# A change to a kernel

A Trainium2 kernel in raw Bass. Each change is traced through the code before it is run; then its result is given, and at the end why.

## The inputs

From the reference program:

~~~python
kernel_name = 'mk_conv_attn_hybrid_d2_conv_nchw512_r4_2ff3ba'
~~~

The reference program's inputs, by name, type and shape:

~~~text
x: float32 [16, 128, 32, 32]
L0_conv_width: float32 []
L0_conv_damp: float32 []
L1_attn_W_q: float32 [128, 128]
L1_attn_W_k: float32 [128, 128]
L1_attn_W_v: float32 [128, 128]
L1_attn_W_out: float32 [128, 128]
L1_ffn_gfc1_w: float32 [128, 128]
L1_ffn_gfc1_b: float32 [128]
L1_ffn_gfc2_w: float32 [8, 128]
L1_ffn_gfc2_b: float32 [8]
L1_ffn_W1: float32 [512, 128]
L1_ffn_b1: float32 [512]
L1_ffn_W2: float32 [128, 512]
L1_ffn_b2: float32 [128]
L1_ffn_ln_g: float32 [128]
L1_ffn_ln_b: float32 [128]
L1_ffn_tv_W1: float32 [8, 512, 128]
L1_ffn_tv_b1: float32 [8, 512]
L1_ffn_tv_W2: float32 [8, 128, 512]
L1_ffn_tv_b2: float32 [8, 128]
L1_ffn_tv_ln_g: float32 [8, 128]
L1_ffn_tv_ln_b: float32 [8, 128]
~~~

## The kernel

This version passes the check below. Parts that the changes do not touch are left out, as marked.

~~~python
from contextlib import ExitStack
import numpy as np
import concourse.bass as bass
from concourse import mybir
F32 = mybir.dt.float32
F16 = mybir.dt.float16
BF16 = mybir.dt.bfloat16
ALU = mybir.AluOpType
ACT = mybir.ActivationFunctionType
AX = mybir.AxisListType
B, C, T = 16, 128, 1024
P = 128
TILES = T // P
NT = B * TILES
HALF = 4
NHALF = NT // HALF
NH, DH = 8, 16
VW = DH + 1
NP = NH // 2
F, E = 512, 8
FC = F // P
# ... lines 22 to 26 left out
NG = B // GB
FI = P // E
FO = F // FI
DO = C // FI
BW = F * C // P
# ... lines 32 to 48 stand in the diff
                    ("hidden_2", 0), ("hidden_hi_2", 0), ("finish", 3)]
FFN_VECTOR_ORDER = [("copy_z", 0), ("stats", 2), ("hidden_lo_0", 1), ("hidden_lo_2", 1), ("add_up", 3),
                    ("mean_var", 2), ("add_eps", 2), ("hidden_hi_1", 0), ("copy_w2", 0), ("shift", 2),
                    ("hidden_hi_3", 0), ("hidden_lo_1", 0), ("hidden_lo_3", 0)]
FFN_GPSIMD_ORDER = [("rsqrt", 2), ("gain", 2)]
def before(stage, other):
    names = [name for name, _ in TENSOR_ORDER]
    skew = dict(TENSOR_ORDER)
    return skew[other] - skew[stage] + (0 if names.index(other) < names.index(stage) else 1)
_COLS = [("cas", P), ("ident", P), ("maskneg", P), ("blk", 2 * VW), ("delta", FI), ("delta2", FI),
         ("onehot", B), ("pos", 1), ("fmask", 1), ("nodc", 1), ("lncoef", P), ("mhalf", HALF)]
# ... lines 60 to 92 left out
def build(nc, d):
    top = ExitStack()
    with top:
        def sb(ctx, name, shape, dt=F32):
            return ctx.enter_context(nc.sbuf_tensor(name, shape, dt))
        def sem(name):
            return top.enter_context(nc.semaphore(name))
        kc = sb(top, "consts", [P, NCONST])
        identb = sb(top, "ident_bf16", [P, P], BF16)
        identh = sb(top, "ident_f16", [P, P], F16)
# ... lines 103 to 130 left out
        s_const = sem("const_loaded")
        s_scal = sem("scalars_loaded")
        s_wts = sem("square_weights_loaded")
        s_small = sem("small_weights_loaded")
        NSMALL = 16 * (1 + 8 + 2 + E)
        s_inv = sem("inverse_ready")
        s_wtr = sem("weights_turned")
        s_wtc = sem("turned_weights_copied")
        x_loaded = [sem(f"x_loaded_{i}") for i in range(2)]
        ones_set = sem("ones_set")
        t1_stored = [sem(f"t1_stored_{i}") for i in range(TILES // 2)]
        ln_done, g2_ready = sem("merged_ln_done"), sem("gate2_ready")
        s_base = sem("base_weights_loaded")
        s_bhi = sem("base_hi_ready")
        s_blo = sem("base_lo_ready")
        base_stored = sem("base_parts_stored")
        base_placed = sem("base_rows_placed")
        s_dch = sem("setup_vector_chain")
        s_ach = sem("setup_scalar_chain")
        s_pch = sem("setup_tensor_chain")
        s_gch = sem("setup_gpsimd_chain")
        early = ExitStack()
        with ExitStack() as su:
            xf = sb(early, "x_f32", [P, 2, HALF * P])
            pk = sb(early, "qk_parts", [P, 4, 2, NH, 4 * DH], F16)
            vp = sb(early, "v_parts", [P, 8, NH, 2 * DH + 1], F16)
            sone = sb(early, "state_ones", [P, NP, 2 * VW])
            yt = sb(early, "t1", [P, TILES, C])
# ... lines 159 to 162 left out
            bwh = sb(early, "base_ffn_hi", [P, 2, BW], F16)
            bwl = sb(early, "base_ffn_lo", [P, 2, BW], F16)
# ... lines 165 to 172 left out
            pa = su.enter_context(nc.psum_tensor("setup_psum", [P, 8, 512], F32))
            SQ = ["L1_attn_W_q", "L1_attn_W_k", "L1_attn_W_v", "L1_attn_W_out", "L1_ffn_gfc1_w"]
            with nc.Block() as block:
                @block.sync
                def _(sp):
                    sp.dma_start(kc[:, :], d["consts"]).then_inc(s_const, 16)
                    sp.dma_start(wid[:, :], d["L0_conv_width"].partition_broadcast(P)).then_inc(s_scal, 16)
                    sp.dma_start(dmp[:, :], d["L0_conv_damp"].partition_broadcast(P)).then_inc(s_scal, 16)
                    for i, name in enumerate(SQ):
                        sp.dma_start(wsq[:, i, :], d[name]).then_inc(s_wts, 16)
# ... lines 183 to 185 left out
                    for i, name in enumerate(("W1", "W2")):
                        flat = d["L1_ffn_" + name].rearrange("a b -> (a b)").rearrange("(p w) -> p w", p=P)
                        sp.dma_start(bw[:, i, :], flat).then_inc(s_base, 16)
# ... lines 189 to 241 left out
                def _(pool):
# ... lines 243 to 245 left out
                    for pair in range(TILES // 2):
                        nc.gpsimd.memset(yt[:, 2 * pair, 0:1], 0.0).then_inc(t1_stored[pair], 16)
                    nc.gpsimd.memset(sone[:, :, :], 1.0)
                    nc.gpsimd.memset(pk[:, :, :, :, :], 0.0)
                    nc.gpsimd.memset(vp[:, :, :, DH:DH + 1], VS).then_inc(ones_set, 1)
                @block.scalar
                def _(act):
# ... lines 253 to 255 left out
                    nc.scalar.activation(bwh[:, :, :], bw[:, :, :], ACT.Copy, scale=WS).then_inc(s_bhi, 1)
                @block.tensor
                def _(pe):
# ... lines 259 to 262 left out
                    for i in range(5):
                        last = nc.tensor.transpose(pa[:, 2 + i // 4, (i % 4) * 128:(i % 4) * 128 + 128], wsq[:, i, :],
                                                   ident)
                    last.then_inc(s_wtr, 1)
# ... lines 267 to 273 left out
        with early, ExitStack() as pa_:
            xh = sb(pa_, "x_hi", [P, 2, HALF * P], F16)
            xl = sb(pa_, "x_lo", [P, 2, HALF * P], F16)
            eq = sb(pa_, "exp_qk", [P, 4, 2 * C])
            rq = sb(pa_, "relu_qk", [P, 4, 2 * C])
            qk = sb(pa_, "qk_f32", [P, 4, 2 * C])
            qkT = sb(pa_, "qkT_parts", [P, 4, 2, NP, P], F16)
            ah = sb(pa_, "scores_hi", [P, 2, NH * P], F16)
            al = sb(pa_, "scores_lo", [P, 2, NH * P], F16)
            sm = sb(pa_, "state_f32", [P, 2, NP, 2 * VW])
            sp2 = sb(pa_, "state_parts", [P, 4, 2, NP, 2 * VW], F16)
            o_ = sb(pa_, "attn_out", [P, 2, C])
            oT = sb(pa_, "attn_outT", [P, 2, C])
            z_ = sb(pa_, "z", [P, 2, C])
            st = sb(pa_, "stats1", [P, 4, 16])
            st2 = sb(pa_, "stats2", [P, 4, 16])
            dn = sb(pa_, "denominators", [P, 2, 2, NH])
            gjunk = sb(pa_, "gate_hidden", [P, P])
# ... lines 292 to 298 stand in the diff
            p_m2 = pa_.enter_context(nc.psum_tensor("p_m2", [P, 512], F32))
# ... lines 300 to 315 stand in the diff
                    eng.wait_ge(s, value)
            def batch(stages, b, old=True, new=True):
                for slot in range(TILES):
                    for k, stage_ in stages:
                        t = slot - k
                        if t >= 0 and new:
                            stage_(b, t)
                        elif t < 0 and old:
                            stage_(b - 1, t + TILES)
            def run(eng, order, stages):
                stages = [(skew, stages[name]) for name, skew in order]
                batch(stages, 0, old=False)
                with eng.Fori(1, B) as b:
                    batch(stages, b)
                batch(stages, B, new=False)
            def cap(n):
                return min(n, NT) if isinstance(n, int) else n
# ... lines 333 to 361 stand in the diff
                        sp.dma_start(dst[0:E, :], d["L1_ffn_" + tvn]).then_inc(s_small, 16)
                        sp.dma_start(dst[E:E + 1, :], d["L1_ffn_" + base].unsqueeze(0)).then_inc(s_small, 16)
                    sp.dma_start(gf1b[:, :], d["L1_ffn_gfc1_b"].unsqueeze(1)).then_inc(s_small, 16)
                    sp.dma_start(gf2b[:, :], d["L1_ffn_gfc2_b"].unsqueeze(1)).then_inc(s_small, 16)
# ... lines 366 to 387 stand in the diff
                def _(pe):
                    mm = nc.tensor.matmul
                    banks = [{"conv": (bn1,), "out_project": (t1_ready,), "gate": (gate_ready,)},
                             {"turn_out": (oT_ready,), "turn_z": (zhi_ready, zlo_ready)}]
                    def bank_read(stage, n):
                        uses = [u for u in banks if stage in u][0]
                        order = [name for name, _ in TENSOR_ORDER if name in uses]
                        previous = order[order.index(stage) - 1]
                        assert TILES - dict(TENSOR_ORDER)[stage] - before(stage, previous) + 1 > 0
                        if isinstance(n, int):
# ... lines 398 to 403 left out
                    def conv(b, t):
                        n = TILES * b + t
                        hf, j = t // HALF, t % HALF
                        if j % 2 == 0:
                            pe.wait_ge(xh_ready, TILES // 2 * b + t // 2 + 1)
                            pe.wait_ge(xl_ready, TILES // 2 * b + t // 2 + 1)
# ... lines 410 to 414 left out
                    def project(b, t):
                        n = TILES * b + t
                        hf, j = t // HALF, t % HALF
                        if j % 2 == 0:
                            pe.wait_ge(xh_ready, TILES // 2 * b + t // 2 + 1)
                            pe.wait_ge(xl_ready, TILES // 2 * b + t // 2 + 1)
                        at_least(pe, exp_ready, n)
                        at_least(pe, relu_ready, n)
                        at_least(pe, vlo_ready, n)
# ... lines 424 to 426 left out
                        mm(p_in[:, :], xl[:, hf, cols], wh[:, C:4 * C], start=False, stop=True).then_inc(in_done, 1)
                    def state(b, t):
                        if t == TILES - 1:
# ... lines 430 to 436 stand in the diff
                            pe.wait_ge(ones_set, 1)
                        at_least(pe, sm_ready, (TILES - 1) * b + t)
                        for a in range(NP):
                            kk = pk[:, t % 4, 1, 2 * a:2 * a + 2, :].rearrange("p h c -> p (h c)")
                            mm(sbank[:, a, :], kk, vp[:, t, 2 * a:2 * a + 2, 0:VW],
                               start=(t == 0 and a == 0), stop=False, skip_group_check=True)
                            last = mm(sbank[:, a, :].rearrange("p (h w) -> p h w", w=VW)[:, :, 0:DH], kk,
# ... lines 444 to 464 stand in the diff
                            mm(bank, identb[:, :], maskb[:, :].unsqueeze(1).broadcast_to([P, NP, P]),
                               start=True, stop=False, skip_group_check=True)
                            for a in range(NP):
                                last = mm(bank[:, a * P:(a + 1) * P],
                                          qkT[r:r + 64, t % 4, 1, a, :], qkT[r:r + 64, t % 4, 0, a, :],
                                          start=False, stop=True, skip_group_check=True)
                            last.then_inc(sc_done[eo], 1)
                        return stage_
                    def values(b, t):
# ... lines 474 to 478 left out
                        if t:
                            pe.wait_ge(sp_ready, (TILES - 1) * b + t)
                        for h in range(NH):
# ... lines 482 to 487 left out
                            last = mm(num[:, h, :], lo, vp[:, t, h, 0:VW], start=False, stop=True,
                                      skip_group_check=True)
                        if t:
                            for a in range(NP):
                                for part in range(2):
                                    last = mm(p_o[:, 2 * VW * a:2 * VW * (a + 1)], qkT[:, t % 4, 0, a, :],
                                              sp2[:, (t - 1) % 4, part, a, :], start=False, stop=True,
                                              skip_group_check=True)
                        last.then_inc(av_done, 1)
                    def turn_out(b, t):
# ... lines 498 to 511 left out
                    def turn_z(b, t):
                        n = TILES * b + t
                        pe.wait_ge(z_ready, n + 1)
                        bank_read("turn_z", n)
                        nc.tensor.transpose(p_m2[:, P:2 * P], z_[:, t % 2, :], ident).then_inc(zt_done, 1)
                    def gate(b, t):
                        n = TILES * b + t
                        pe.wait_ge(zhi_ready, n + 1)
                        pe.wait_ge(zlo_ready, n + 1)
                        bank_read("gate", n)
                        g = p_m1[:, P:2 * P]
                        hi, lo = zh[:, bass.ds(n * P, P)], zl[:, bass.ds(n * P, P)]
                        mm(g, gfh[:, :], hi, start=True, stop=False)
# ... lines 525 to 531 stand in the diff
                    pe.wait_ge(exp_ready, NT)
                    pe.wait_ge(relu_ready, NT)
                    pe.wait_ge(vlo_ready, NT)
                    pe.wait_ge(s_small, NSMALL)
# ... lines 536 to 540 left out
                def _(act):
                    def split_x(b, t):
# ... lines 543 to 550 left out
                        nc.scalar.activation(xh[:, hf, cols], xf[:, hf, cols], ACT.Copy).then_inc(xh_ready, 1)
                    def tv_hi(b, t):
                        if t:
                            return
                        act.wait_ge(ones_set, 1)
# ... lines 556 to 558 left out
                    def read_t1(b, t):
# ... lines 560 to 564 left out
                        nc.scalar.activation(yt[:, t, :], p_m1[:, 0:P], ACT.Copy, scale=1.0 / WSI).then_inc(t1_ready, 1)
                    def v_hi(b, t):
# ... lines 567 to 570 left out
                        nc.scalar.activation(vp[:, t, :, 0:DH],
                                             p_in[:, 2 * C:3 * C].rearrange("p (h i) -> p h i", i=DH),
                                             ACT.Copy, scale=st[:, t % 4, 8:9]).then_inc(vhi_ready, 1)
                    def exp_qk(b, t):
# ... lines 575 to 580 left out
                    def relu_qk(b, t):
# ... lines 582 to 584 left out
                        at_least(act, qk_ready, n - 3)
                        nc.scalar.activation(rq[:, t % 4, :], p_in[:, 0:2 * C], ACT.Relu, scale=st[:, t % 4, 8:9])\
                            .then_inc(relu_ready, 1)
                    def copy_out(b, t):
                        n = TILES * b + t
# ... lines 590 to 602 stand in the diff
                            at_least(act, av_done, n - 1)
                            act.wait_ge(sc_done[eo], n + 1)
                            cols = slice(eo * 512, (eo + 1) * 512)
                            nc.scalar.activation(ah[:, t % 2, cols], p_a[:, cols], ACT.Relu).then_inc(ahi_ready[eo], 1)
                        return stage_
                    def z_hi(b, t):
                        n = TILES * b + t
                        act.wait_ge(ones_set, 1)
                        act.wait_ge(zt_done, n + 1)
                        nc.scalar.activation(zh[:, bass.ds(n * P, P)], p_m2[:, P:2 * P], ACT.Copy).then_inc(zhi_ready, 1)
                    def gate_relu(b, t):
                        n = TILES * b + t
                        if isinstance(n, int) and n == 0:
                            act.wait_ge(s_small, NSMALL)
                        act.wait_ge(ones_set, 1)
                        act.wait_ge(gt_done, n + 1)
# ... lines 619 to 625 stand in the diff
                def _(dve):
                    def stats1(b, t):
                        n = TILES * b + t
                        dve.wait_ge(conv_done, n + 1)
                        nc.vector.bn_stats(st[:, t % 4, 0:6], p_m1[:, 2 * P:3 * P]).then_inc(bn1, 1)
                    def mean_var1(b, t):
                        n = TILES * b + t
                        dve.wait_ge(ones_set, 1)
                        dve.wait_ge(bn1, n + 1)
                        nc.vector.bn_aggr(st[:, t % 4, 6:8], st[:, t % 4, 0:6]).then_inc(mv1, 1)
                    def tv_lo(b, t):
# ... lines 637 to 640 left out
                        nc.vector.scalar_tensor_tensor(tv[1][:, :, cols], tvs[:, :, :], WS, tv[0][:, :, cols],
                                                       ALU.mult, ALU.subtract).then_inc(tv_split, 1)
# ... lines 643 to 647 left out
                    def eps2(b, t):
                        n = TILES * b + t
                        dve.wait_ge(mv2, n + 1)
                        nc.vector.tensor_scalar(st2[:, t % 4, 9:10], st2[:, t % 4, 7:8], EPS, None, ALU.add)\
                            .then_inc(ve2, 1)
                    def v_lo(b, t):
# ... lines 654 to 657 left out
                        nc.vector.scalar_tensor_tensor(
                            vp[:, t, :, VW:VW + DH], p_in[:, 2 * C:3 * C].rearrange("p (h i) -> p h i", i=DH),
                            st[:, t % 4, 8:9], vp[:, t, :, 0:DH], ALU.mult, ALU.subtract).then_inc(vlo_ready, 1)
                    def make_qk(b, t):
                        n = TILES * b + t
                        dve.wait_ge(exp_ready, n + 1)
                        dve.wait_ge(relu_ready, n + 1)
# ... lines 665 to 680 stand in the diff
                        m = (TILES - 1) * b + t
                        dve.wait_ge(su_done, m + 1)
                        at_least(dve, sp_ready, m if t == 0 else m - 1)
                        nc.vector.tensor_tensor(sm[:, t % 2, :, :], sbank,
                                                kcol("blk").unsqueeze(1).broadcast_to([P, NP, 2 * VW]), ALU.mult)\
                            .then_inc(sm_ready, 1)
                    def scores_lo(eo):
                        def stage_(b, t):
                            n = TILES * b + t
                            at_least(dve, av_done, n - 1)
                            dve.wait_ge(ahi_ready[eo], n + 1)
                            cols = slice(eo * 512, (eo + 1) * 512)
                            nc.vector.scalar_tensor_tensor(al[:, t % 2, cols], p_a[:, cols], 0.0, ah[:, t % 2, cols],
                                                           ALU.max, ALU.subtract).then_inc(alo_ready[eo], 1)
                        return stage_
                    def denominator(b, t):
                        n = TILES * b + t
                        dve.wait_ge(av_done, n + 1)
# ... lines 699 to 711 left out
                    def stats2(b, t):
                        n = TILES * b + t
                        dve.wait_ge(t1_ready, n + 1)
                        nc.vector.bn_stats(st2[:, t % 4, 0:6], yt[:, t, :]).then_inc(bn2, 1)
                    def mean_var2(b, t):
                        n = TILES * b + t
                        dve.wait_ge(ones_set, 1)
                        dve.wait_ge(bn2, n + 1)
                        nc.vector.bn_aggr(st2[:, t % 4, 6:8], st2[:, t % 4, 0:6]).then_inc(mv2, 1)
                    def z_lo(b, t):
                        n = TILES * b + t
                        dve.wait_ge(zhi_ready, n + 1)
                        cols = bass.ds(n * P, P)
                        nc.vector.tensor_tensor(zl[:, cols], p_m2[:, P:2 * P], zh[:, cols], ALU.subtract)\
                            .then_inc(zlo_ready, 1)
                    dve.wait_ge(s_bhi, 1)
# ... lines 728 to 734 stand in the diff
                        "z_lo": z_lo})
                    dve.wait_ge(ln_done, 1)
                    nc.vector.tensor_copy(gf2T[:, :], p_in[:, 0:E]).then_inc(g2_ready, 1)
                    nc.vector.tensor_copy(lng[:, :], p_in[:, C:2 * C])
                    nc.vector.tensor_copy(lnb[:, :], p_in[:, 2 * C:2 * C + 1])
                    dve.wait_ge(g2_ready, 1)
                    nc.vector.tensor_copy(gf2rep[:, :, :], gf2T[:, :].unsqueeze(2).broadcast_to([P, E, FI]))
                @block.gpsimd
                def _(pool):
                    mhalf = kc[:, COL["mhalf"][0]:COL["mhalf"][0] + 1]
                    def rsqrt1(b, t):
                        n = TILES * b + t
                        s = st[:, t % 4, :]
                        pool.wait_ge(ve1, n + 1)
                        nc.gpsimd.tensor_tensor(s[:, 8:9], s[:, 9:10], mhalf, ALU.pow).then_inc(rstd1, 1)
                    def rsqrt2(b, t):
                        n = TILES * b + t
# ... lines 752 to 760 stand in the diff
                            last = nc.gpsimd.tensor_tensor(lo, src, pk[:, t % 4, w, :, 0:DH], ALU.subtract)
                        last.then_inc(lo_ready, 1)
                    def state_hi(b, t):
                        if t == TILES - 1:
                            return
                        m = (TILES - 1) * b + t
                        pool.wait_ge(sm_ready, m + 1)
                        at_least(pool, av_done, TILES * b + t - 2)
                        nc.gpsimd.tensor_tensor(sp2[:, t % 4, 0, :, :], sm[:, t % 2, :, :], sone[:, :, :], ALU.mult)\
                            .then_inc(sh_ready, 1)
                    def state_lo(b, t):
                        if t == TILES - 1:
                            return
                        pool.wait_ge(sh_ready, (TILES - 1) * b + t + 1)
                        nc.gpsimd.tensor_tensor(sp2[:, t % 4, 1, :, :], sm[:, t % 2, :, :], sp2[:, t % 4, 0, :, :],
                                                ALU.subtract).then_inc(sp_ready, 1)
                    def split_x(b, t):
                        if t % 2:
                            return
                        hf, j = t // HALF, t % HALF
                        cols = slice(j * P, (j + 2) * P)
# ... lines 782 to 805 stand in the diff
            gsum = sb(pb, "gate_hidden_batch_sums", [P, B])
            gbf = sb(pb, "gate_blocks_f32", [P, B, FI])
            gbh = sb(pb, "gate_blocks_hi", [P, B, FI], F16)
            gbl = sb(pb, "gate_blocks_lo", [P, B, FI], F16)
            b1m = sb(pb, "merged_b1", [P, FC, B])
            b1s = sb(pb, "merged_b1_of_batch", [P, 2, FC])
            b2s = sb(pb, "merged_b2_rows", [64, C], F16)
            b2f = sb(pb, "merged_b2_f32", [B, C])
            wm1 = [sb(pb, f"merged_W1_{s}", [P, GB * F], F16) for s in ("hi", "lo")]
            wm2 = [sb(pb, f"merged_W2_{s}", [P, FC, GB * C], F16) for s in ("hi", "lo")]
# ... lines 816 to 827 left out
            ps = pb.enter_context(nc.psum_tensor("psb", [P, 8, 512], F32))
            (b1_ready, gs_ready, g_done, g9r, b12_done, b_chain, gb_ready, mg_done, mhi_ready, mlo_ready,
             z_copied, w2_copied, f2_done, fbn, fmv, fve, frs, fsh, n_ready, gain_ready, v_ready,
             t_done, ob_ready) = [sem(s) for s in (
# ... lines 832 to 834 left out
            up_done, h_ready, hhi_ready, hlo_ready = [[sem(f"{s}_{c}") for c in range(FC)] for s in
                                                      ("up_done", "h_ready", "hhi_ready", "hlo_ready")]
            b2_cleared = sem("b2_rows_cleared")
            t1_loaded = [sem(f"t1_loaded_{i}") for i in range(2)]
            out_stored = [sem(f"out_stored_{i}") for i in range(2)]
            NB_ = 16
            NQ = 2 * GB
            def at_least(eng, s, value):
                if not isinstance(value, int) or value > 0:
                    eng.wait_ge(s, value)
            HB = 4
            MERGE_PARTS = [range(0, 7), range(7, 12), range(12, NB_)]
            def run(eng, g, order, stages, merge_next=None):
                stages = [(skew, stages[name]) for name, skew in order]
                for slot in range(HB):
                    for k, stage_ in stages:
                        if slot >= k:
                            stage_(g, 0, slot - k)
                with eng.Fori(1, NQ // HB) as pair:
                    for slot in range(HB):
                        for k, stage_ in stages:
                            stage_(g, pair + (slot - k) // HB, (slot - k) % HB)
                for slot in range(NQ, NQ + HB - 1):
                    for k, stage_ in stages:
                        if slot - k < NQ:
                            stage_(g, (slot - k) // HB, (slot - k) % HB)
                    if merge_next and g + 1 < NG:
                        merge_next(g + 1, MERGE_PARTS[slot - NQ])
            def merged_views(kind, i, part):
                src = ps[:, i % 4, :].rearrange("p (j m) -> p m j", j=4)
                if kind == 0:
                    dst = wm1[part][:, :].rearrange("p (m o) -> p m o", o=FO)[:, :, 4 * i:4 * i + 4]
                else:
                    dst = wm2[part][:, i // 2, :].rearrange("p (m o) -> p m o", o=DO)
                    dst = dst[:, :, 4 * (i % 2):4 * (i % 2) + 4]
                return src, dst
            with nc.Block() as block:
                @block.sync
                def _(sp):
                    def load(g, bl, hf):
                        q = NQ * g + 2 * bl + hf
                        if not (isinstance(bl, int) and bl == 0):
                            sp.wait_ge(v_ready, q - 1)
                        sp.dma_start(t1b[:, hf, :, :].rearrange("p a c -> p (a c)"), d["t1"][bass.ds(q * P, P), :])\
                            .then_inc(t1_loaded[hf], 16)
                    def store(g, bl, hf):
                        b = GB * g + bl
                        sp.wait_ge(ob_ready, 2 * b + hf + 1)
                        sp.dma_start(d["out"][bass.ds(b * P, P), hf * 512:(hf + 1) * 512], ob[:, hf, :])\
                            .then_inc(out_stored[hf], 16)
                    for g in range(NG):
                        if g:
                            sp.wait_ge(v_ready, NQ * g)
# ... lines 888 to 895 left out
                    sp.wait_ge(out_stored[0], 16 * (B + 1))
                    sp.wait_ge(out_stored[1], 16 * (B + 1))
                @block.tensor
                def _(pe):
# ... lines 900 to 902 left out
                    mm(ps[0:E, 5, 0:B], gf2T[:, :], gsum[:, :], start=True, stop=True).then_inc(g_done, 1)
                    def merge_biases():
# ... lines 905 to 908 left out
                        mm(ps[0:B, 7, 0:C], g9[:, :], t9b2[:, :], start=True, stop=True).then_inc(b12_done, 1)
                    def merge(g, banks_):
                        for k in banks_:
# ... lines 912 to 917 left out
                            for j in range(4):
# ... lines 919 to 930 left out
                                last = mm(o, base[:, c0:c0 + P], delta2h[:, :, :].rearrange("p b i -> p (b i)"),
                                          start=False, stop=True)
                            last.then_inc(mg_done, 1)
# ... lines 934 to 944 left out
                    def down(j):
                        def stage_(g, pair, h):
# ... lines 947 to 956 left out
                            for c in range(FC):
# ... lines 958 to 962 left out
                                last = mm(o, lo, w2b[:, bb, 0, c, :], start=False, stop=(c == FC - 1))
                            if j == HALF - 1:
                                last.then_inc(f2_done, 1)
                        return stage_
                    def turn(g, pair, h):
                        q, hf = NQ * g + HB * pair + h, h % 2
                        pe.wait_ge(v_ready, q + 1)
                        at_least(pe, ob_ready, q)
                        for j in range(HALF):
                            last = nc.tensor.transpose(ps[:, 6 + hf, j * P:(j + 1) * P], rn[:, hf, j, :], ident)
                        last.then_inc(t_done, 1)
# ... lines 974 to 984 left out
                def _(act):
                    def merged_hi(g, banks_):
                        for k in banks_:
# ... lines 988 to 993 left out
                            src, dst = merged_views(kind, i, 0)
                            nc.scalar.activation(dst, src, ACT.Copy).then_inc(mhi_ready, 1)
# ... lines 996 to 1015 left out
                    def normalise(g, pair, h):
                        q, hf = NQ * g + HB * pair + h, h % 2
                        act.wait_ge(fsh, q + 1)
                        at_least(act, t_done, q - 1)
                        for j in range(HALF):
                            last = nc.scalar.activation(rn[:, hf, j, :], ps[:, 4 + hf, j * P:(j + 1) * P], ACT.Identity,
                                                        bias=rr[:, hf, 1, j:j + 1], scale=rr[:, hf, 0, j:j + 1])
                        last.then_inc(n_ready, 1)
# ... lines 1024 to 1036 left out
                def _(dve):
# ... lines 1038 to 1052 left out
                    nc.vector.tensor_tensor(gbl[:, :, :], gbf[:, :, :], gbh[:, :, :], ALU.subtract).then_inc(gb_ready, 1)
# ... lines 1054 to 1060 left out
                    def merged_lo(g, banks_):
                        for k in banks_:
                            kind, i = k // 8, k % 8
                            dve.wait_ge(mhi_ready, NB_ * g + k + 1)
                            src, hi = merged_views(kind, i, 0)
                            _, lo = merged_views(kind, i, 1)
                            nc.vector.tensor_tensor(lo, src, hi, ALU.subtract).then_inc(mlo_ready, 1)
                    def copy_z(g, pair, h):
# ... lines 1069 to 1074 left out
                        for part, src in enumerate((zh, zl)):
                            last = nc.vector.tensor_copy(zs[:, hf, part, :], src[:, bass.ds(q * HALF * P, HALF * P)])
                        last.then_inc(z_copied, 1)
                    def copy_w2(g, pair, h):
# ... lines 1079 to 1084 left out
                        for part in range(2):
                            last = nc.vector.tensor_copy(w2b[:, bb, part, :, :], wm2[part][:, :, bass.ds(bl * C, C)])
# ... lines 1087 to 1102 left out
                    def stats(g, pair, h):
                        q, hf = NQ * g + HB * pair + h, h % 2
                        dve.wait_ge(f2_done, q + 1)
                        for j in range(HALF):
                            last = nc.vector.bn_stats(rs[:, hf, j, :], ps[:, 4 + hf, j * P:(j + 1) * P])
                        last.then_inc(fbn, 1)
                    def mean_var(g, pair, h):
# ... lines 1110 to 1112 left out
                        for j in range(HALF):
                            last = nc.vector.bn_aggr(rmv[:, hf, j, :], rs[:, hf, j, :])
# ... lines 1115 to 1162 left out
def kernel(**inputs):
# ... lines 1164 to 1175 left out
    for name, a in arrays.items():
        aps[name[3:]] = nc.dram_tensor(name, a.shape, mybir.dt.from_np(a.dtype), kind="ExternalInput").ap()
    aps["t1"] = nc.dram_tensor("t1_rows", (NHALF * P, HALF * C), F32, kind="Internal").ap()
    aps["base_parts"] = nc.dram_tensor("base_parts", (2, 2, P, BW), F16, kind="Internal").ap()
    aps["out"] = nc.dram_tensor("out_0", (B * C, T), F32, kind="ExternalOutput").ap()
# ... lines 1181 to 1183 left out
~~~

## The check

Each version is built for the chip and then run in the instruction-level simulator with its race detector on. The run must end, and the outputs must be finite and agree with the reference within bounds. A version can fail by a data race, a semaphore race, a deadlock, NaN or inf, wrong values, a read of memory that it has not written, or a refusal by the build. The simulator fills memory that was never written with NaN and refuses most reads of bytes that still belong to an earlier tile. The race detector takes semaphore waits and drains, with what follows from them, as order. Queue order serves between TensorE's matmuls and transposes, except in the row-tile case below; on another engine it does not order a compute instruction's write after an earlier compute instruction's read, whatever the distance. It also counts as data races, when nothing orders them, two engines on one PSUM bank and 32-partition quadrant, reads included; two matmuls from different row tiles of one tiling mode into one bank and quadrant; and two Pool instructions in which different Q7 cores both read or both write the same 16 partitions, the cores being counted from each operand's start partition. A wait on an engine's compute instruction covers its earlier compute instructions. Most reads of SBUF or PSUM bytes last written under another tensor's name are refused, padding included.

## Change 1, to the kernel above

~~~diff
--- before.py
+++ after.py
@@ -32,17 +32,18 @@
 TVW = FO * C // B
 EPS = 1e-5
 BIG = -1.0e30
-TENSOR_ORDER = [("scores_0", 3), ("scores_1", 3), ("turn", 2), ("turn_out", 5), ("conv", 0), ("values", 4),
+TENSOR_ORDER = [("scores_0", 3), ("scores_1", 3), ("turn_out", 5), ("conv", 0), ("values", 4),
                 ("gate", 8), ("turn_z", 7), ("project", 0), ("state", 1), ("out_project", 5)]
 SCALAR_ORDER = [("split_x", 0), ("z_hi", 8), ("exp_qk", 1), ("relu_qk", 1), ("read_t1", 6), ("tv_hi", 0),
-                ("v_hi", 1), ("scores_hi_0", 3), ("scores_hi_1", 3), ("copy_out", 5), ("copy_qk", 2),
+                ("v_hi", 1), ("scores_hi_0", 3), ("scores_hi_1", 3), ("copy_out", 5), ("q_hi", 1),
                 ("gate_relu", 8)]
 VECTOR_ORDER = [("denominator", 5), ("read_state", 2), ("invert", 5), ("z_lo", 8), ("divide", 5),
-                ("make_qk", 1), ("stats2", 6), ("qk_hi", 1), ("stats1", 0), ("mean_var2", 6), ("tv_lo", 0),
+                ("make_qk", 1), ("normalise", 7), ("stats2", 6), ("stats1", 0), ("mean_var2", 6), ("tv_lo", 0),
                 ("v_lo", 1), ("mean_var1", 0), ("eps1", 0), ("eps2", 6), ("scores_lo_0", 3),
                 ("scores_lo_1", 3)]
-GPSIMD_ORDER = [("rsqrt2", 7), ("split_x", 0), ("state_hi", 2), ("normalise", 7), ("state_lo", 2),
-                ("qk_lo", 1), ("rsqrt1", 0), ("centre", 6)]
+GPSIMD_ORDER = [("rsqrt2", 7), ("split_x", 0), ("state_hi", 2), ("state_lo", 2),
+                ("k_hi", 1), ("qk_lo", 1), ("rsqrt1", 0)]
+SYNC_ORDER = [("load_x", 3), ("load_tv", 3), ("store", 7), ("turn", 2)]
 FFN_TENSOR_ORDER = [("up_0", 0), ("up_3", 0), ("up_1", 0), ("down_0", 1), ("down_1", 1), ("down_2", 1),
                     ("down_3", 1), ("up_2", 0), ("turn", 3)]
 FFN_SCALAR_ORDER = [("hidden_3", 0), ("hidden_1", 0), ("hidden_hi_0", 0), ("hidden_0", 0), ("normalise", 2),
@@ -292,7 +293,6 @@
             tvs = sb(pa_, "tv_share", [P, 2, TVW])
             p_in = pa_.enter_context(nc.psum_tensor("p_in", [P, 3 * C], F32))
             p_m1 = pa_.enter_context(nc.psum_tensor("p_m1", [P, 512], F32))
-            p_tr = pa_.enter_context(nc.psum_tensor("p_tr", [P, 2, NP, P], F16))
             p_a = pa_.enter_context(nc.psum_tensor("p_a", [P, NH * P], F32))
             p_o = pa_.enter_context(nc.psum_tensor("p_o", [P, 512], F32))
             p_s = pa_.enter_context(nc.psum_tensor("p_s", [P, 512], F32))
@@ -300,16 +300,17 @@
             num = p_o[:, 0:NH * VW].rearrange("p (h w) -> p h w", w=VW)
             sbank = p_s[:, 0:NP * 2 * VW].rearrange("p (a w) -> p a w", w=2 * VW)
             (xh_ready, xl_ready, conv_done, in_done, bn1, mv1, ve1, rstd1, vhi_ready, exp_ready, relu_ready, vlo_ready,
-             qk_ready, hi_ready, lo_ready, tr_done, qkT_ready, su_done, sm_ready, sh_ready, sp_ready,
+             qk_ready, qhi_ready, khi_ready, lo_ready, su_done, sm_ready, sh_ready, sp_ready,
              av_done, den1, den2, o_ready, ot_done, oT_ready, wo_done,
-             t1_ready, bn2, mv2, ve2, rstd2, zc_ready, z_ready, zt_done, zhi_ready, zlo_ready, gt_done, gate_ready) = [
+             t1_ready, bn2, mv2, ve2, rstd2, z_ready, zt_done, zhi_ready, zlo_ready, gt_done, gate_ready) = [
                 sem(s) for s in (
                     "xh_ready xl_ready conv_done in_done bn1 mv1 ve1 rstd1 vhi_ready exp_ready relu_ready vlo_ready "
-                    "qk_ready hi_ready lo_ready tr_done qkT_ready su_done sm_ready sh_ready sp_ready "
+                    "qk_ready qhi_ready khi_ready lo_ready su_done sm_ready sh_ready sp_ready "
                     "av_done den1 den2 o_ready ot_done oT_ready wo_done "
-                    "t1_ready bn2 mv2 ve2 rstd2 zc_ready z_ready zt_done zhi_ready zlo_ready gt_done gate_ready").split()]
+                    "t1_ready bn2 mv2 ve2 rstd2 z_ready zt_done zhi_ready zlo_ready gt_done gate_ready").split()]
             sc_done, ahi_ready, alo_ready = [[sem(f"{name}_{eo}") for eo in range(2)] for name in
                                              ("sc_done", "ahi_ready", "alo_ready")]
+            qk_turned = [sem(f"qk_turned_{i}") for i in range(4)]
             tv_loaded, tv_hi_ready, tv_split = sem("tv_loaded"), sem("tv_hi_ready"), sem("tv_split")
             def at_least(eng, s, value):
                 if not isinstance(value, int) or value > 0:
@@ -333,29 +334,43 @@
             with nc.Block() as block:
                 @block.sync
                 def _(sp):
-                    def load(b, hf):
-                        q = 2 * b + hf
-                        at_least(sp, xh_ready, 2 * (q - 1))
-                        at_least(sp, xl_ready, 2 * (q - 1))
-                        sp.dma_start(xf[:, hf, :], d["x"][bass.ds(b * P, P), hf * HALF * P:(hf + 1) * HALF * P])\
+                    def load_x(b, t):
+                        if t % HALF:
+                            return
+                        hf = t // HALF
+                        sp.wait_ge(ones_set, 1)
+                        sp.wait_ge(xl_ready, TILES // 2 * b + 2 * (hf + 1))
+                        sp.dma_start(xf[:, hf, :], d["x"][bass.ds((b + 1) * P, P), hf * HALF * P:(hf + 1) * HALF * P])\
                             .then_inc(x_loaded[hf], 16)
-                    def load_tv(b):
-                        if not isinstance(b, int):
-                            sp.wait_ge(tv_split, b)
+                    def turn(b, t):
+                        n = TILES * b + t
+                        parts = n + 1 if isinstance(n, int) else sp.to_reg(n + 1)
+                        sp.wait_ge(ones_set, 1)
+                        sp.wait_ge(lo_ready, parts)
+                        sp.dma_start_transpose(qkT[:, t % 4, :, :, :].rearrange("p w a c -> p (w a) c"),
+                                               pk[:, t % 4, :, :, :].rearrange("p w h c -> p (w h c)"))\
+                            .then_inc(qk_turned[t % 4], 16)
+                    def load_tv(b, t):
+                        if t != 1:
+                            return
+                        sp.wait_ge(ones_set, 1)
+                        sp.wait_ge(tv_split, b + 1)
+                        tv_rows(b + 1)
+                    def tv_rows(b):
                         for i, src in enumerate((d["L1_ffn_tv_W1"].rearrange("e (i o) d -> (e i) (o d)", i=FI),
                                                  d["L1_ffn_tv_W2"].rearrange("e (i o) f -> (e i) (o f)", i=FI))):
                             sp.dma_start(tvs[:, i, :], src[:, bass.ds(b * TVW, TVW)]).then_inc(tv_loaded, 16)
-                    def store(b, pair):
+                    def store(b, t):
+                        if t % 2 == 0:
+                            return
+                        pair = t // 2
                         hf, i = pair // 2, pair % 2
+                        sp.wait_ge(ones_set, 1)
                         sp.wait_ge(t1_ready, TILES * b + 2 * (pair + 1))
                         sp.dma_start(d["t1"][bass.ds((2 * b + hf) * P, P), 2 * C * i:2 * C * (i + 1)],
                                      yt[:, 2 * pair:2 * pair + 2, :].rearrange("p a c -> p (a c)"))\
                             .then_inc(t1_stored[pair], 16)
-                    load_tv(0)
-                    for part, (done, src) in enumerate(((s_bhi, bwh), (s_blo, bwl))):
-                        sp.wait_ge(done, 1)
-                        sp.dma_start(d["base_parts"][part].rearrange("i p w -> p i w"), src[:, :, :])\
-                            .then_inc(base_stored, 16)
+                    tv_rows(0)
                     sp.dma_start(g2n[:, :], d["L1_ffn_gfc2_w"]).then_inc(s_small, 16)
                     for dst, tvn, base in ((l9g, "tv_ln_g", "ln_g"), (l9b, "tv_ln_b", "ln_b"),
                                            (t9b1, "tv_b1", "b1"), (t9b2, "tv_b2", "b2")):
@@ -366,22 +381,25 @@
                     for e in range(E):
                         sp.dma_start(gf2brep[e * FI:(e + 1) * FI, :],
                                      d["L1_ffn_gfc2_b"][e:e + 1].partition_broadcast(FI)).then_inc(s_small, 16)
+                    stages = [(skew, {"load_x": load_x, "load_tv": load_tv, "store": store, "turn": turn}[name])
+                              for name, skew in SYNC_ORDER]
+                    no_loads = [(skew, {"store": store, "turn": turn}[name])
+                                for name, skew in SYNC_ORDER if not name.startswith("load")]
+                    batch(stages, 0, old=False)
+                    for part, (done, src) in enumerate(((s_bhi, bwh), (s_blo, bwl))):
+                        sp.wait_ge(done, 1)
+                        sp.dma_start(d["base_parts"][part].rearrange("i p w -> p i w"), src[:, :, :])\
+                            .then_inc(base_stored, 16)
                     sp.wait_ge(base_stored, 32)
                     for i, rows in enumerate((w1s, w2s)):
                         for part in range(2):
                             sp.dma_start(rows[part * FI:(part + 1) * FI, :],
                                          d["base_parts"][part, i].rearrange("(a r) w -> a (r w)", a=FI))\
                                 .then_inc(base_placed, 16)
-                    with sp.Fori(1, B) as b:
-                        load(b, 0)
-                        load_tv(b)
-                        store(b - 1, 0)
-                        store(b - 1, 1)
-                        load(b, 1)
-                        store(b - 1, 2)
-                        store(b - 1, 3)
-                    for pair in range(TILES // 2):
-                        store(B - 1, pair)
+                    with sp.Fori(1, B - 1) as b:
+                        batch(stages, b)
+                    batch(no_loads, B - 1)
+                    batch(no_loads, B, new=False)
                     for pair in range(TILES // 2):
                         sp.wait_ge(t1_stored[pair], 16 * (B + 1))
                 @block.tensor
@@ -430,7 +448,7 @@
                             return
                         n = TILES * b + t
                         pe.wait_ge(lo_ready, n + 1)
-                        pe.wait_ge(hi_ready, n + 1)
+                        pe.wait_ge(khi_ready, n + 1)
                         pe.wait_ge(vlo_ready, n + 1)
                         pe.wait_ge(vhi_ready, n + 1)
                         if n == 0 if isinstance(n, int) else False:
@@ -444,21 +462,10 @@
                                       vp[:, t, 2 * a:2 * a + 2, VW:VW + DH],
                                       start=False, stop=True, skip_group_check=True)
                         last.then_inc(su_done, 1)
-                    def turn(b, t):
-                        n = TILES * b + t
-                        pe.wait_ge(lo_ready, n + 1)
-                        pe.wait_ge(hi_ready, n + 1)
-                        at_least(pe, qkT_ready, n)
-                        for w in range(2):
-                            for a in range(NP):
-                                last = nc.tensor.transpose(
-                                    p_tr[:, w, a, :], pk[:, t % 4, w, 2 * a:2 * a + 2, :].rearrange("p h c -> p (h c)"),
-                                    identh[:, :])
-                        last.then_inc(tr_done, 1)
                     def scores(eo):
                         def stage_(b, t):
                             n = TILES * b + t
-                            pe.wait_ge(qkT_ready, n + 1)
+                            pe.wait_ge(qk_turned[t % 4], 32 * b + 16 * (t // 4 + 1))
                             at_least(pe, ahi_ready[eo], n)
                             at_least(pe, alo_ready[eo], n)
                             bank, r = p_a[:, eo * 512:(eo + 1) * 512], 64 * eo
@@ -525,7 +532,7 @@
                         mm(g, gfl[:, :], hi, start=False, stop=False)
                         mm(g, gfh[:, :], lo, start=False, stop=True).then_inc(gt_done, 1)
                     pe.wait_ge(ones_set, 1)
-                    run(pe, TENSOR_ORDER, {"conv": conv, "project": project, "state": state, "turn": turn,
+                    run(pe, TENSOR_ORDER, {"conv": conv, "project": project, "state": state,
                         "scores_0": scores(0), "scores_1": scores(1),
                         "values": values, "turn_out": turn_out, "out_project": out_project, "turn_z": turn_z,
                         "gate": gate})
@@ -590,13 +597,14 @@
                         act.wait_ge(ot_done, n + 1)
                         at_least(act, wo_done, n - 1)
                         nc.scalar.activation(oT[:, t % 2, :], p_m2[:, 0:P], ACT.Copy).then_inc(oT_ready, 1)
-                    def copy_qk(b, t):
-                        n = TILES * b + t
-                        act.wait_ge(tr_done, n + 1)
+                    def q_hi(b, t):
+                        n = TILES * b + t
+                        act.wait_ge(qk_ready, n + 1)
                         at_least(act, av_done, n - 3)
-                        nc.scalar.activation(qkT[:, t % 4, :, :, :].rearrange("p w a c -> p (w a c)"),
-                                             p_tr[:, :, :, :].rearrange("p w a c -> p (w a c)"), ACT.Copy)\
-                            .then_inc(qkT_ready, 1)
+                        src = qk[:, t % 4, 0:C].rearrange("p (h i) -> p h i", i=DH)
+                        dst = pk[:, t % 4, 0, :, :].rearrange("p h (a b i) -> p h a b i", a=2, b=2)[:, :, :, 0, :]
+                        nc.scalar.activation(dst, src.unsqueeze(2).broadcast_to([P, NH, 2, DH]), ACT.Copy)\
+                            .then_inc(qhi_ready, 1)
                     def scores_hi(eo):
                         def stage_(b, t):
                             n = TILES * b + t
@@ -619,7 +627,7 @@
                         nc.scalar.activation(gjunk[:, :], p_m1[:, P:2 * P], ACT.Relu, bias=gf1b[:, 0:1], scale=1.0 / WS,
                                              accum_out=ghs[:, bass.ds(n, 1)]).then_inc(gate_ready, 1)
                     run(act, SCALAR_ORDER, {"tv_hi": tv_hi, "split_x": split_x, "read_t1": read_t1, "v_hi": v_hi,
-                        "exp_qk": exp_qk, "relu_qk": relu_qk, "copy_qk": copy_qk,
+                        "exp_qk": exp_qk, "relu_qk": relu_qk, "q_hi": q_hi,
                         "scores_hi_0": scores_hi(0), "scores_hi_1": scores_hi(1),
                         "copy_out": copy_out, "z_hi": z_hi, "gate_relu": gate_relu})
                 @block.vector
@@ -665,16 +673,13 @@
                         at_least(dve, lo_ready, n - 3)
                         nc.vector.scalar_tensor_tensor(qk[:, t % 4, :], eq[:, t % 4, :], 1.0, rq[:, t % 4, :],
                                                        ALU.min, ALU.add).then_inc(qk_ready, 1)
-                    def qk_hi(b, t):
-                        n = TILES * b + t
-                        dve.wait_ge(qk_ready, n + 1)
-                        at_least(dve, tr_done, n - 3)
-                        for w in range(2):
-                            src = qk[:, t % 4, w * C:(w + 1) * C].rearrange("p (h i) -> p h i", i=DH)
-                            dst = pk[:, t % 4, w, :, :].rearrange("p h (a b i) -> p h a b i", a=2, b=2)
-                            dst = dst[:, :, :, 0, :] if w == 0 else dst[:, :, 0, :, :]
-                            last = nc.vector.tensor_copy(dst, src.unsqueeze(2).broadcast_to([P, NH, 2, DH]))
-                        last.then_inc(hi_ready, 1)
+                    def normalise(b, t):
+                        n = TILES * b + t
+                        dve.wait_ge(mv2, n + 1)
+                        dve.wait_ge(rstd2, n + 1)
+                        at_least(dve, zt_done, n - 1)
+                        nc.vector.tensor_scalar(z_[:, t % 2, :], yt[:, t, :], st2[:, t % 4, 6:7], st2[:, t % 4, 8:9],
+                                                ALU.subtract, ALU.mult).then_inc(z_ready, 1)
                     def read_state(b, t):
                         if t == TILES - 1:
                             return
@@ -728,7 +733,7 @@
                     nc.vector.scalar_tensor_tensor(bwl[:, :, :], bw[:, :, :], WS, bwh[:, :, :], ALU.mult, ALU.subtract)\
                         .then_inc(s_blo, 1)
                     run(dve, VECTOR_ORDER, {"tv_lo": tv_lo, "stats1": stats1, "mean_var1": mean_var1, "v_lo": v_lo,
-                        "make_qk": make_qk, "qk_hi": qk_hi, "read_state": read_state,
+                        "make_qk": make_qk, "normalise": normalise, "read_state": read_state,
                         "scores_lo_0": scores_lo(0), "scores_lo_1": scores_lo(1), "denominator": denominator,
                         "invert": invert, "divide": divide,
                         "stats2": stats2, "mean_var2": mean_var2, "eps1": eps1, "eps2": eps2,
@@ -752,9 +757,19 @@
                         s = st2[:, t % 4, :]
                         pool.wait_ge(ve2, n + 1)
                         nc.gpsimd.tensor_tensor(s[:, 8:9], s[:, 9:10], mhalf, ALU.pow).then_inc(rstd2, 1)
+                    def k_hi(b, t):
+                        n = TILES * b + t
+                        made, used = (n + 1, n - 3) if isinstance(n, int) else (pool.to_reg(n + 1), pool.to_reg(n - 3))
+                        pool.wait_ge(ones_set, 1)
+                        pool.wait_ge(qk_ready, made)
+                        at_least(pool, av_done, used)
+                        src = qk[:, t % 4, C:2 * C].rearrange("p (h i) -> p h i", i=DH)
+                        dst = pk[:, t % 4, 1, :, 0:2 * DH].rearrange("p h (b i) -> p h b i", b=2)
+                        nc.gpsimd.tensor_copy(dst, src.unsqueeze(2).broadcast_to([P, NH, 2, DH])).then_inc(khi_ready, 1)
                     def qk_lo(b, t):
                         n = TILES * b + t
-                        pool.wait_ge(hi_ready, n + 1)
+                        pool.wait_ge(qhi_ready, n + 1)
+                        pool.wait_ge(khi_ready, n + 1)
                         for w in range(2):
                             src = qk[:, t % 4, w * C:(w + 1) * C].rearrange("p (h i) -> p h i", i=DH)
                             lo = pk[:, t % 4, w, :, (1 + w) * DH:(2 + w) * DH]
@@ -782,24 +797,9 @@
                         pool.wait_ge(xh_ready, TILES // 2 * b + t // 2 + 1)
                         nc.gpsimd.tensor_tensor(xl[:, hf, cols], xf[:, hf, cols], xh[:, hf, cols], ALU.subtract)\
                             .then_inc(xl_ready, 1)
-                    def centre(b, t):
-                        n = TILES * b + t
-                        pool.wait_ge(mv2, n + 1)
-                        at_least(pool, zt_done, n)
-                        nc.gpsimd.tensor_tensor(z_[:, t % 2, :], yt[:, t, :],
-                                                st2[:, t % 4, 6:7].broadcast_to([P, C]), ALU.subtract)\
-                            .then_inc(zc_ready, 1)
-                    def normalise(b, t):
-                        n = TILES * b + t
-                        pool.wait_ge(zc_ready, n + 1)
-                        pool.wait_ge(rstd2, n + 1)
-                        nc.gpsimd.tensor_tensor(z_[:, t % 2, :], z_[:, t % 2, :],
-                                                st2[:, t % 4, 8:9].broadcast_to([P, C]), ALU.mult)\
-                            .then_inc(z_ready, 1)
                     run(pool, GPSIMD_ORDER, {"rsqrt1": rsqrt1, "qk_lo": qk_lo,
                         "state_hi": state_hi, "state_lo": state_lo, "split_x": split_x,
-                        "rsqrt2": rsqrt2,
-                        "centre": centre, "normalise": normalise})
+                        "rsqrt2": rsqrt2, "k_hi": k_hi})
         with ExitStack() as pb:
             grep = sb(pb, "gate_by_row", [P, B])
             g9 = sb(pb, "gate_and_one", [E + 1, B])
~~~

### Trace

1. Hunks in order.
 - Order tables: `turn` leaves PE and enters new `SYNC_ORDER` at skew 2; `copy_qk` becomes `q_hi` (ACT, skew 1); `qk_hi` leaves DVE; `normalise` (7) moves to DVE; Pool loses `centre` and gains `k_hi` (1).
 - PSUM `p_tr` goes.
 - Semaphores: `hi_ready` splits into `qhi_ready`/`khi_ready`; `tr_done`, `qkT_ready` and `zc_ready` go; `qk_turned[4]` comes.
 - SP: staged `load_x`, `load_tv`, `store` and a DMA transpose; the base stores move after batch 0.
 - PE: `state` waits `khi_ready`; `scores` waits `qk_turned`.
 - ACT, DVE and Pool bodies change to match.

2. Space and bank sharing. PSUM falls from 8 banks to 7: p_in, p_m1, p_a (two), p_o, p_s and p_m2. SBUF gains nothing. `bank_read` filters `TENSOR_ORDER` by stages that do not include `turn`, so its relative orders are unchanged.

3. Is the DMA transpose legal? The Trainium skill's DMA page wants HWDGE, an SBUF destination, 2-byte elements, partitions in multiples of 16 and 32-byte alignment. Here SP issues it, qkT is F16 in SBUF, and there are 128 partitions with slot offsets of 2048 bytes. The source is [128, 1024], the destination [128, 8, 128]. Block (w a) holds heads 2a and 2a+1 with 64 columns each, as the removed PE transpose wrote. Only SP transposes, so the two-stream corruption does not arise. How the builder takes a three-dimensional destination is not printed; the block form is the natural reading.

4. Are all pk bytes written before the transpose? Per head there are 64 columns. For q, `q_hi` writes 0:16 and 32:48, and `qk_lo` writes 16:32. For k, `k_hi` writes 0:32, and lo is 32:48. The remainder is zeroed by `memset(pk...)`, covered by `ones_set`. `turn` waits `lo_ready` n+1, and `qk_lo` waits both hi semaphores, so every writer is behind that wait.

5. Reuse of pk[t%4] at n=4. Readers of tile 0 are `state` (PE), the transpose DMA and `qk_lo`. `q_hi` and `k_hi` wait `av_done` ≥ 1, that is `values`(0). PE issued `state`(0) at slot 1 and `values`(0) at slot 4, and PE waited `qk_turned[0]` in `scores`(0). `qk_lo`(0) is covered through `qk_ready`: `make_qk`(4) waits `lo_ready` ≥ 1. At t=7 `state` returns, but `scores` still waits the DMA. All readers precede the writes.

6. Reuse of qkT. `turn`(4) waits `lo_ready` 5, which follows `qhi_ready` 5, which follows `av_done` ≥ 1. `scores`(0) and `values`(0) on PE are therefore finished.

7. `qk_turned` arithmetic. Tile n=8b+t is use 2b+t//4+1 of its semaphore: b=0, t=0 gives 16; t=4 gives 32; b=1, t=0 gives 48; b=15, t=7 gives 480+32=512. Could two DMAs share a semaphore in flight? Turn n+4 needs `av_done` n+1, after `scores`(n) consumed turn n; never two at once.

8. Buffer qk: `make_qk`(n) waits `lo_ready` n-3; `qk_lo`(n-4) waited both hi copies, so the three readers are done.

9. `normalise` on DVE. It waits `mv2`, `rstd2` and `zt_done` n-1, so `turn_z`(n-2) has left z_[t%2]. Its fp32 [P,1] scalars share a dtype. Could `mean_var2`(n) overwrite st2 6:8 while `normalise`(n-4) reads it? `mean_var2` waits `bn2` n+1, set by `stats2`(n) at slot n+6, later on DVE than `normalise`(n-4) at slot n+3; that wait covers it. `rsqrt2`(n) waits `ve2`, later still.

10. yt: does `read_t1`(n+8) race with the DVE read in `normalise`(n)? Lines 560-564 are left out. `z_hi`(n) on ACT, slot n+8, waits `zt_done` n+1, which follows `z_ready` n+1; `read_t1`(n+8) comes at slot n+14. The printed chain orders it.

11. Removed waits. Pool no longer waits `mv2` and `zt_done`; `rsqrt2` keeps `ve2`, and z_ belongs to DVE now. PE no longer waits `qkT_ready` or `hi_ready`; p_tr is gone and `khi_ready` covers k.

12. SP loads. `load_x` at t=0 (slot 3) waits `xl_ready` 4b+2, splits at slots 0 and 2; at t=4 (slot 7) it waits 4b+4, the split at slot 6. Pool's split waits `xh_ready`, so both readers of xf are covered. Batch 0 loads batch 1; the loop b=1..14 loads 2..15; `no_loads` then drains batch 15. `load_tv` waits `tv_split` b+1, and `tv_lo` reads tv[0] from `tv_hi`, so both readers of tvs are done. Stores per pair number 16; with the initial 16 the last wait is 16*17, matching `16 * (B + 1)`.

13. Deadlock over a middle slot s. `scores`(s-3) heads PE and needs SP slot s-1, which needs Pool slot s-2. DVE `normalise`(s-7) needs `rsqrt2` at the head of Pool slot s, hence Pool slot s-1, whose `rsqrt1` needs DVE slot s-1 only. Pool `qk_lo`(s-1) needs `q_hi`, late on ACT slot s, which needs `sc_done` and `ot_done` from early PE. PE `state` waits `qk_lo` after `gate`, `turn_z` and `project`, which need DVE's `normalise`, `stats1` and `v_lo`; none wait on `state` of that slot. `turn_z` needs `z_ready` from the same slot, whose chain does not return to PE's later stages. No cycle is found.

14. Base stores after batch 0: `s_bhi` and `s_blo` are set before the loops, so SP does not stall. `base_stored` 32 still precedes the read back.

15. Operands: `q_hi` and `k_hi` views are [P, 8, 2, 16] on both sides, SBUF only, so Pool is legal and its partitions start at 0. `to_reg` values go straight to waits; the register allocator is not printed.

16. Weighing: no fault followed to an end. The riskiest access is the DMA transpose into qkT[t%4], closed by `lo_ready` through `at_least(act, av_done, n - 3)` and by `qk_turned[t % 4]`. What is left is builder behaviour on the transpose shape and registers. The forecast is a pass.

Verdict before the run: it passes the check (chance of passing: 76 in 100).

### Result

The version passed the check. It also gave the right result on a Trainium2 chip.

## Why change 1 passed

A near version deadlocked:

~~~text
DeadlockException: Deadlock detected!
simulate(): machine quiescent with 7 timeline(s) still parked — deadlock:
  Core 0: SP waits for PL, PL waits for ACT, ACT waits for PE, PE waits for SP.
  The program has branches, so an instruction said to be still to come may never run.
  Core 0: SP is stuck at I-216 (DMACopy, kernel.py:343): xl_ready (Sem126) is 3 and must be >= 4. PL I-3770 (TensorTensor, kernel.py:796) would add 1, but comes 4 instructions after I-3764, where PL is stuck; 4 more instructions would add to it.
[cut]
~~~

From that version to this one:

~~~diff
--- before.py
+++ after.py
@@ -44,5 +44,5 @@
 GPSIMD_ORDER = [("rsqrt2", 7), ("split_x", 0), ("state_hi", 2), ("state_lo", 2),
                 ("k_hi", 1), ("qk_lo", 1), ("rsqrt1", 0)]
-SYNC_ORDER = [("load_x", 0), ("load_tv", 0), ("store", 7), ("turn", 2)]
+SYNC_ORDER = [("load_x", 3), ("load_tv", 3), ("store", 7), ("turn", 2)]
 FFN_TENSOR_ORDER = [("up_0", 0), ("up_3", 0), ("up_1", 0), ("down_0", 1), ("down_1", 1), ("down_2", 1),
                     ("down_3", 1), ("up_2", 0), ("turn", 3)]
@@ -345,6 +345,7 @@
                     def turn(b, t):
                         n = TILES * b + t
+                        parts = n + 1 if isinstance(n, int) else sp.to_reg(n + 1)
                         sp.wait_ge(ones_set, 1)
-                        sp.wait_ge(lo_ready, n + 1)
+                        sp.wait_ge(lo_ready, parts)
                         sp.dma_start_transpose(qkT[:, t % 4, :, :, :].rearrange("p w a c -> p (w a) c"),
                                                pk[:, t % 4, :, :, :].rearrange("p w h c -> p (w h c)"))\
@@ -759,7 +760,8 @@
                     def k_hi(b, t):
                         n = TILES * b + t
+                        made, used = (n + 1, n - 3) if isinstance(n, int) else (pool.to_reg(n + 1), pool.to_reg(n - 3))
                         pool.wait_ge(ones_set, 1)
-                        pool.wait_ge(qk_ready, n + 1)
-                        at_least(pool, av_done, n - 3)
+                        pool.wait_ge(qk_ready, made)
+                        at_least(pool, av_done, used)
                         src = qk[:, t % 4, C:2 * C].rearrange("p (h i) -> p h i", i=DH)
                         dst = pk[:, t % 4, 1, :, 0:2 * DH].rearrange("p h (b i) -> p h b i", b=2)
~~~

The new ring runs through SP, which now issues both the x loads and the transposes in order. At t=4 of batch 0, `load_x` waits for `xl_ready` 4, which Pool's `split_x(6)` supplies in slot 6. By then `scores(2)` (PE slot 5) needs `turn(2)`, which SP issues in slot 4.

In the near version `("load_x", 0)` puts that load in slot 4, ahead of `turn(2)`. The message shows SP there with `xl_ready` at 3, needing 4. PE then lacks `qk_turned[2]`, and ACT's `scores_hi` in slot 5 lacks `sc_done`, so `q_hi(4)`, later in that slot, does not run. Pool likely sits at `qk_lo(4)` on `qhi_ready`, shortly before the split. That is the printed ring: SP, PL, ACT, PE, SP.

`("load_x", 3)` moves the load to slot 7, after `turn(4)` went out in slot 6. Pool's slot 6 then depends only on transposes already issued. The rule is the code's: each engine issues its waits in program order, so a wait ahead of `turn` must not need work that depends on that `turn`.

The trace in hindsight. The forecast was right. Step 12 decided it with the correct slots: the load in slot 7 waits for the split of slot 6. Step 13 walked the ring of `turn`, `scores`, `q_hi` and `qk_lo` but left the SP load out of it, so the near version's cycle was closed by step 12's numbers and not by an explicit argument. The recounts hold: 7 PSUM banks, 512 for `qk_turned`, 16*17 for the stores.

Step 3's reading of the three-dimensional destination was a guess, and step 15 left register allocation open; the build, the check and the chip run settle both. Step 10 worked around left-out lines, and step 12's remark on `tv_lo` leans on some.

To carry over. When a DMA that other engines wait for is moved onto a queue that also issues loads, check for each load's wait, slot by slot, whether its producer depends on a DMA the same queue issues later.
